# A change to a kernel

A Trainium2 kernel in raw Bass. Each change is traced through the code before it is run; then its result is given, and at the end why.

## The inputs

From the reference program:

~~~python
kernel_name = 'mk_adj_resnorm_d2_adj_768_4b7732'
~~~

The reference program's inputs, by name, type and shape:

~~~text
x: float32 [128, 64, 768]
adj: bool [128, 64, 64]
L0_gnn_W: float32 [12, 768, 64]
L0_gnn_b: float32 [64]
L0_gnn_w_src: float32 [12, 64, 1]
L0_gnn_w_dst: float32 [12, 64, 1]
L0_gnn_H_w: float32 [768, 768]
L0_gnn_H_b: float32 [768]
L1_gnn_Wq: float32 [768, 768]
L1_gnn_bq: float32 [768]
L1_gnn_Wk: float32 [768, 768]
L1_gnn_bk: float32 [768]
L1_gnn_Wv: float32 [768, 768]
L1_gnn_bv: float32 [768]
L1_gnn_Wf: float32 [768, 768]
L1_gnn_bf: float32 [768]
~~~

## The kernel

This version passes the check below. Parts that the changes do not touch are left out, as marked.

~~~python
from contextlib import ExitStack
import concourse.bass as bass
from concourse import mybir
F32 = mybir.dt.float32
F32R = mybir.dt.float32r
U8 = mybir.dt.uint8
U16 = mybir.dt.uint16
I32 = mybir.dt.int32
ALU = mybir.AluOpType
ACT = mybir.ActivationFunctionType
AX_X = mybir.AxisListType.X
P = 128
NODES = 64
D = 768
KC = D // P
HALF = D // 2
HEADS0, E0 = 12, 64
HEADS1, E1 = 6, 128
SCALE1 = float(1.0 / (E1 ** 0.5))
LEAKY = 0.2
MASKED0 = -999.0
MASKED1 = -9000000000000000.0
EPS = 1e-5
RSQRT_SEED = float(0x5F3759DF)
GT = 2
GN = GT * P
def banks(ps):
    return ps[:, :, 0:HALF]
def per_head(sb, heads):
    return sb.rearrange("p (a m) -> p a m", a=heads)
def over(col, heads, n):
    return col.unsqueeze(2).to_broadcast([col.shape[0], heads, n])
def rsqrt_seed(dve, var, v, y, seed, eps, done):
    done(dve.tensor_scalar(v, var, eps, None, ALU.add))
    done(dve.tensor_single_scalar(seed, v.bitcast(I32), 1, ALU.arith_shift_right))
    done(dve.tensor_scalar(y.bitcast(I32), seed, -1.0, RSQRT_SEED, ALU.mult, ALU.add))
def rsqrt_round(dve, v, y, q, r, done):
    done(dve.tensor_tensor(q, y, y, ALU.mult))
    done(dve.tensor_tensor(q, q, v, ALU.mult))
    done(dve.tensor_scalar(r, q, 0.375, -1.25, ALU.mult, ALU.add))
    done(dve.tensor_tensor(r, r, q, ALU.mult))
    done(dve.scalar_tensor_tensor(out=y, in0=r, scalar=1.875, in1=y, op0=ALU.add, op1=ALU.mult))
RSQRT_STEPS = 13
def product(pe, out, left, right):
    terms = [(c, a, b) for c in range(KC) for a, b in ((0, 0), (0, 1), (1, 0))]
    for n, (c, a, b) in enumerate(terms):
        ins = pe.matmul(out, left[a][c], right[b][c], start=(n == 0), stop=(n == len(terms) - 1))
    return ins
def identity(pool, ident, ones, sem_ones, sem_ident):
    pool.wait_ge(sem_ones, 1)
    pool.affine_select(out=ident, in_=ones, compare_op=ALU.is_equal, fill=0.0, base=0,
                       pattern=[[-1, P]], channel_multiplier=1).then_inc(sem_ident, 1)
def two_graph_layers(nc, x, adj, W0, b0, w_src, w_dst, H_t, H_b, Wq, bq, Wk, bk, Wv, bv, Wf, bf, out):
    NT = x.shape[0] // P
    NG = x.shape[0] // GN
    HB = HEADS0 // 2
    EW = E0 + 1
    BLK = 512
    PAIRS = HEADS1 // 2
    PN = 2 * GT
    EARLY = 6
    PREFETCH = 14
    feat_rows = nc.dram_tensor("feat_scratch", list(x.shape), F32).ap()
    gate_rows = nc.dram_tensor("gate_scratch", list(x.shape), F32).ap()
    dst_rows = nc.dram_tensor("dst_scratch", [2, P * HEADS0], F32).ap()
    def tiles(a):
        return a.rearrange("(t p) d -> t p d", p=P)
    def groups(a):
        return a.rearrange("(g t p) d -> g p t d", t=GT, p=P)
    x_t, adj_t, feat_t, gate_t = tiles(x), tiles(adj), tiles(feat_rows), tiles(gate_rows)
    x_g, adj_g, out_g = groups(x), groups(adj), groups(out)
    with ExitStack() as ctx:
        def sem(name):
            return ctx.enter_context(nc.semaphore(name))
        base = -(-nc.sbuf_base // 32) * 32
        def at(offset, name, shape, dt=F32):
            return nc.alloc_sbuf_tensor_at(name, shape, dt, offset=base + offset)
        MAT = KC * D * 4
        wq_hi, wq_lo, wk_hi, wk_lo = (at(n * MAT, name, [P, KC, D], F32R)
# ... lines 80 to 85 left out
        wq_raw, wk_raw, wv_raw, wf_raw = (at(n * MAT, name, [P, KC, D])
                                          for n, name in ((1, "wq_raw"), (3, "wk_raw"), (5, "wv_raw"), (7, "wf_raw")))
        feat_first = at(0, "feat_first", [P, GT, D])
        gate_first = at(GT * D * 4, "gate_first", [P, GT, D])
        BOTH = 8 * MAT
        ident = at(BOTH, "ident", [P, P])
# ... lines 92 to 96 left out
        S = BOTH + 800 + GT * D * 4
        xT = at(S, "xT", [P, 2, 2, KC, P], F32R)
        xT_raw = at(S, "xT_raw", [P, 2, 2, KC, P])
        planes = at(3 * MAT + 4 * D * 4, "planes", [P, 2, D], U16)
        planesT = at(3 * MAT + 5 * D * 4, "planesT", [P, 2, D], U16)
        wsrc_all = at(S + 12288, "wsrc_all", [P, D])
        wdst_all = at(S + 15360, "wdst_all", [P, D])
# ... lines 104 to 137 left out
        feat_in = at(S + 24512, "feat_in", [P, D])
        gate_in = at(S + 27584, "gate_in", [P, D])
# ... lines 140 to 145 left out
        with ExitStack() as banks0:
            ps_hg = banks0.enter_context(nc.psum_tensor("ps_hg", [P, 3 * BLK], F32))
            ps_t = banks0.enter_context(nc.psum_tensor("ps_t", [P, 2, BLK], F32))
            ps_pv = banks0.enter_context(nc.psum_tensor("ps_pv", [P, 2, BLK], F32))
        ps_k, ps_s, ps_pt, ps_c, ps_a0, ps_a1, ps_a2, ps_q = (
            ctx.enter_context(nc.psum_tensor(name, [P, BLK], F32))
# ... lines 152 to 162 left out
        x_in, xT_done, split_done, turned, joined, hi_done, lo_done = (
            sem(n) for n in ("x_in", "xT_done", "split_done", "turned", "joined", "hi_done", "lo_done"))
        adj_in = [sem(f"adj_in{s}") for s in range(4)]
        h_done, g_done, pt_done, pv_done = (sem(n) for n in ("h_done", "g_done", "pt_done", "pv_done"))
        tanh_done, h_copied, mask_done, thdst_done, thsrc_done, dst_done, src_done = (
            sem(n) for n in ("tanh_done", "h_copied", "mask_done", "thdst_done", "thsrc_done", "dst_done", "src_done"))
# ... lines 169 to 173 left out
        z_done, gate_done, feat_stored, gate_stored = (
            sem(n) for n in ("z_done", "gate_done", "feat_stored", "gate_stored"))
        w1_in = [sem(f"w1_in{n}") for n in range(4 * KC)]
# ... lines 177 to 181 left out
        fg_first = [sem(f"fg_first{t}") for t in range(GT)]
# ... lines 183 to 195 left out
        def graph(g):
            return slice(g * NODES, (g + 1) * NODES)
        def copy_block(copy, buf, t, g, signal):
            s = graph(g)
            out_ = probs1T[s, buf, :, s].rearrange("p (h t) n -> p h t n", t=GT)[:, :, t, :]
            src_ = ps_pt[t * NODES:(t + 1) * NODES, 0:2 * P].rearrange("p (h n) -> p h n", h=2)[:, :, s]
            copy(out_, src_).then_inc(signal, 1)
        w0_chunks = [(src_, c, raw[:, c, cols], w0_hi[:, c, cols], w0_lo[:, c, cols])
                     for src_, raw, cols in ((W0, w0_raw, slice(0, D)), (H_t, w0_raw, slice(D, 2 * D))) for c in range(KC)]
        w1_chunks = [(src_, c, raw[:, c, :], hi[:, c, :], lo[:, c, :])
                     for src_, raw, hi, lo in ((Wq, wq_raw, wq_hi, wq_lo), (Wk, wk_raw, wk_hi, wk_lo),
                                               (Wv, wv_raw, wv_hi, wv_lo), (Wf, wf_raw, wf_hi, wf_lo))
                     for c in range(KC)]
        EARLY_W1 = 2 * KC
        def load_chunk(sp, chunk, signal):
            src_, c, raw, _, _ = chunk
            sp.dma_start(raw, src_[c * P:(c + 1) * P, :]).then_inc(signal, 16)
        def w0_round(act, n):
            _, _, raw, hi, _ = w0_chunks[n]
            act.wait_ge(w0_in[n], 16)
            act.copy(hi, raw).then_inc(w0_rounded, 1)
        def w0_rest(dve, n):
            _, _, raw, hi, lo = w0_chunks[n]
            dve.wait_ge(w0_rounded, n + 1)
            dve.tensor_tensor(lo, raw, hi.bitcast(F32), ALU.subtract).then_inc(w0_ready, 1)
        def w1_round(act, n):
            _, _, raw, hi, _ = w1_chunks[n]
            act.wait_ge(w1_in[n], 16)
            act.copy(hi, raw).then_inc(w1_rounded, 1)
        def w1_rest(dve, n):
            _, _, raw, hi, lo = w1_chunks[n]
            dve.wait_ge(w1_rounded, n + 1)
            dve.tensor_tensor(lo, raw, hi.bitcast(F32), ALU.subtract).then_inc(w1_ready, 1)
        @block.sync
        def _(sp):
            def load_x(T):
                sp.dma_start(x_tok[:, :], x_t[T]).then_inc(x_in, 16)
            def load_adj(T):
                sp.dma_start(adj_u8[:, T % 4, :], adj_t[T]).then_inc(adj_in[T % 4], 16)
            def store_gate(T):
                sp.wait_ge(gate_done, 2 * (T + 1))
                sp.dma_start(gate_t[T], gate[:, :]).then_inc(gate_stored, 16)
            def store_feat(T):
                sp.wait_ge(elu_done, T + 1)
                rows = feat_t[T].rearrange("(g n) (half f) -> half n g f", g=2, half=2)
                for half in range(2):
                    sp.dma_start(rows[half], feat[graph(half), :].rearrange("n (g f) -> n g f", g=2)).then_inc(feat_stored, 16)
            def spread_dst(T):
                sp.wait_ge(dst_done, T + 1)
                if T >= 1:
                    sp.wait_ge(sum_done, T)
                sp.dma_start(dst_rows[T % 2].rearrange("(p a) -> p a", p=P), dst[:, :]).then_inc(dst_stored, 16)
                sp.wait_ge(dst_stored, 16 * (T + 1))
                for g in range(2):
                    sp.dma_start(dst_all[graph(g), :],
                                 dst_rows[T % 2][g * D:(g + 1) * D].partition_broadcast(NODES)).then_inc(dst_in, 16)
            def turn_x(T):
                sp.wait_ge(split_done, T - 1)
                if T >= 3:
                    sp.wait_ge(joined, T - 2)
                sp.dma_start_transpose(planesT.rearrange("p h (c n) -> p (h c) n", n=P),
                                       planes.rearrange("p h (c d) -> p (h c) d", d=P)).then_inc(turned, 16)
            load_x(0)
            sp.dma_start(b_less1[:, :], b0.partition_broadcast(P)).then_inc(b_in, 16)
            for n in range(KC):
                load_chunk(sp, w0_chunks[n], w0_in[n])
            sp.wait_ge(xT_done, 1)
            load_x(1)
            for n in range(KC, 2 * KC):
                load_chunk(sp, w0_chunks[n], w0_in[n])
            for T in range(2):
                load_adj(T)
            for out_, row, signal in ((wdst_all, w_dst, wdst_in), (Hb_less1, H_b, Hb_in), (wsrc_all, w_src, wsrc_in)):
                sp.dma_start(out_[:, :], row.partition_broadcast(P)).then_inc(signal, 16)
            sp.wait_ge(xT_done, 2)
            load_x(2)
            for T in range(NT):
                if T >= 1:
                    store_gate(T - 1)
                if T + 2 < NT:
                    turn_x(T + 2)
                    if T + 3 < NT:
                        load_x(T + 3)
                    sp.wait_ge(mask_done, T + 1)
                    load_adj(T + 2)
                spread_dst(T)
                if T >= 2:
                    store_feat(T - 2)
                if T == EARLY - 1:
                    sp.dma_start(x1_tok[0][:, :, :], x_g[0]).then_inc(x1_in[0], 16)
                    for t in range(GT):
                        sp.wait_ge(feat_stored, 32 * (t + 1))
                        sp.wait_ge(gate_stored, 16 * (t + 1))
                        sp.dma_start(feat_first[:, t, :], feat_t[t]).then_inc(fg_first[t], 16)
                        sp.dma_start(gate_first[:, t, :], gate_t[t]).then_inc(fg_first[t], 16)
                if T == NT - 1:
                    sp.wait_ge(joined, NT - 2)
                    for n in range(EARLY_W1 - 2, EARLY_W1):
                        load_chunk(sp, w1_chunks[n], w1_in[n])
                if PREFETCH <= T < PREFETCH + EARLY_W1 - 2:
                    n = T - PREFETCH
                    if n == 0:
                        sp.wait_ge(gated_done, GT)
                        sp.wait_ge(mixed, GT)
                    load_chunk(sp, w1_chunks[n], w1_in[n])
            sp.wait_ge(split_done, NT - 2)
            sp.dma_start(adj1_u8[:, 0], adj_g[0]).then_inc(adj1_in[0], 16)
            sp.dma_start(adj1_u8[:, 1], adj_g[1]).then_inc(adj1_in[1], 16)
            for col, bias in ((bq_col, bq), (bk_col, bk), (bv_col, bv)):
                sp.dma_start(col[:, :], bias).then_inc(cols_in, 16)
            sp.wait_ge(g_done, NT)
            for n in range(EARLY_W1, 4 * KC):
                load_chunk(sp, w1_chunks[n], w1_in[n])
            store_gate(NT - 1)
            store_feat(NT - 2)
            def feat_and_gate(G, t):
                sp.wait_ge(feat_stored, 32 * (GT * G + t + 1))
                sp.wait_ge(gate_stored, 16 * (GT * G + t + 1))
                sp.dma_start(feat_in[:, :], feat_t[GT * G + t]).then_inc(fg_in, 16)
                sp.dma_start(gate_in[:, :], gate_t[GT * G + t]).then_inc(fg_in, 16)
            sp.wait_ge(src_done, NT)
            sp.wait_ge(z_done, NT)
# ... lines 318 to 320 left out
            store_feat(NT - 1)
            sp.wait_ge(gate_stored, 16 * NT)
            sp.dma_start(bf_all[:, :], bf.partition_broadcast(P)).then_inc(bf_in, 16)
            sp.wait_ge(mixed, GT + 1)
# ... lines 325 to 338 left out
                    feat_and_gate(G + 2, 1)
            for s in range(2):
                sp.wait_ge(stored[s], 16 * GT * (NG // 2))
        @block.gpsimd
        def _(pool):
            pool.memset(ones[:, :], 1.0).then_inc(memsets, 1)
            identity(pool, ident[:, :], ones[:, :], memsets, ident_ok)
            def split_x(T):
                pool.wait_ge(x_in, 16 * (T + 1))
                if T >= 3:
                    pool.wait_ge(turned, 16 * (T - 2))
                pool.tensor_copy(planes[:, :, :],
                                 x_tok[:, :].bitcast(U16).rearrange("p (d h) -> p h d", h=2)).then_inc(split_done, 1)
            pool.wait_ge(b_in, 16)
            pool.tensor_scalar(b_less1[:, :], b_less1[:, :], -1.0, None, ALU.add).then_inc(memsets, 1)
            def gated(G, t, feat_, gate_):
                pool.wait_ge(x1_in[G % 2], 16 * (G // 2 + 1))
                if G == 0:
                    pool.wait_ge(fg_first[t], 32)
                else:
                    pool.wait_ge(fg_in, 32 * (GT * (G - 1) + t + 1))
                pool.tensor_tensor(feat_, feat_, x1_tok[G % 2][:, t, :], ALU.subtract).then_inc(delta_done, 1)
                pool.wait_ge(delta_done, GT * G + t + 1)
                pool.tensor_tensor(feat_, feat_, gate_, ALU.mult).then_inc(gated_done, 1)
            for T in range(NT):
                if T + 2 < NT:
                    split_x(T + 2)
                if T == 0:
                    pool.wait_ge(wsrc_in, 16)
                pool.wait_ge(thdst_done, T + 1)
                pool.wait_ge(ident_ok, 1)
                if T >= 1:
                    pool.wait_ge(src_done, T)
                pool.tensor_tensor(th_src[:, :], th[:, :], wsrc_all[:, :], ALU.mult).then_inc(thsrc_done, 1)
                if EARLY <= T < EARLY + GT:
                    t = T - EARLY
                    gated(0, t, feat_first[:, t, :], gate_first[:, t, :])
            pool.wait_ge(src_done, NT)
            pool.wait_ge(split_done, NT - 2)
            pool.memset(probs1T[:, :, :, :], 0.0).then_inc(bd_zero, 1)
            for t in range(GT):
                gated(1, t, feat_in[:, :], gate_in[:, :])
            pool.wait_ge(bf_in, 16)
            for G in range(NG):
                s = G % 2
                pool.wait_ge(x1T_done, 3 * (G + 1))
                for t in range(GT):
                    pool.tensor_tensor(x1_tok[s][:, t, :], x1_tok[s][:, t, :], bf_all[:, :], ALU.add).then_inc(biased, 1)
                if 1 <= G < NG - 1:
                    for t in range(GT):
                        gated(G + 1, t, feat_in[:, :], gate_in[:, :])
        @block.scalar
        def _(act):
            def round_x(T):
                if T < 2:
                    act.wait_ge(xT_done, T + 1)
                    act.copy(xT[:, T % 2, 0, :, :].rearrange("p (b c) n -> p b (c n)", b=2),
                             banks(ps_t)).then_inc(hi_done, 1)
                    return
                act.wait_ge(turned, 16 * (T - 1))
                act.wait_ge(g_done, T - 1)
                act.copy(xT_raw[:, T % 2, 1].rearrange("p c n -> p (c n)").bitcast(U16).rearrange("p (d h) -> p h d", h=2),
                         planesT[:, :, :]).then_inc(joined, 1)
                act.wait_ge(joined, T - 1)
                act.copy(xT[:, T % 2, 0, :, :], xT_raw[:, T % 2, 1, :, :]).then_inc(hi_done, 1)
            def copy_probs(T):
                act.wait_ge(pt_done, T + 1)
                if T >= 1:
                    act.wait_ge(pv_done, T)
                for parity in range(2):
                    for g in range(2):
                        out_ = probsT[graph(g), :, :].rearrange("p (b c two) n -> p b c two n", b=2, two=2)
                        pair = banks(ps_t)[graph(parity), :, :].rearrange("p b (c n) -> p b c n", c=KC // 2)
                        ins = act.copy(out_[:, :, :, parity, :], pair[:, :, :, graph(g)])
                ins.then_inc(ptc_done, 1)
            def gate_of(T):
                act.wait_ge(z_done, T + 1)
                act.activation(gate[:, :], gate[:, :], ACT.Tanh, scale=0.5).then_inc(gate_done, 1)
                act.wait_ge(gate_done, 2 * T + 1)
                act.activation(gate[:, :], gate[:, :], ACT.Copy, scale=0.5, bias=0.5).then_inc(gate_done, 1)
            def mask_of(T):
                act.wait_ge(adj_in[T % 4], 16 * (T // 4 + 1))
                if T >= 2:
                    act.wait_ge(masked_done, T - 1)
                act.activation(not_adj[:, T % 2, :], adj_u8[:, T % 4, :], ACT.Copy, scale=-1.0, bias=1.0).then_inc(mask_done, 1)
            def tanh_h(T):
                act.wait_ge(h_done, T + 1)
                if T >= 1:
                    act.wait_ge(thdst_done, T)
                    act.wait_ge(thsrc_done, T)
                act.activation(th[:, :], ps_hg[:, 0:D], ACT.Tanh).then_inc(tanh_done, 1)
            def exp_scores(T):
                act.wait_ge(shift_done, T + 1)
                act.activation(probs[:, :], logits[:, :], ACT.Exp).then_inc(exp_done, 1)
            def elu_exp(T):
                act.wait_ge(att_done, T + 1)
                if T >= 1:
                    act.wait_ge(feat_stored, 32 * T)
                act.activation(feat[:, :], att[:, :], ACT.Relu, scale=-1.0, bias=-1.0).then_inc(relu_done, 1)
                act.wait_ge(relu_done, T + 1)
                act.activation(feat[:, :], feat[:, :], ACT.Exp, scale=-1.0).then_inc(eexp_done, 1)
            round_x(0)
            for n in range(2 * KC):
                w0_round(act, n)
            for T in range(NT):
                if T >= 2:
                    copy_probs(T - 2)
                if T >= 1:
                    gate_of(T - 1)
                if T == 0:
                    round_x(1)
                    tanh_h(0)
                    mask_of(0)
                    continue
                mask_of(T)
                if T + 1 < NT:
                    round_x(T + 1)
                tanh_h(T)
                if T >= 1:
                    exp_scores(T - 1)
                if T >= 2:
                    elu_exp(T - 2)
                if PREFETCH < T <= PREFETCH + EARLY_W1 - 2:
                    w1_round(act, T - PREFETCH - 1)
            for n in range(EARLY_W1 - 2, EARLY_W1):
                w1_round(act, n)
            def round_x1(G):
                for n in range(3):
                    act.wait_ge(x1T_done, 3 * G + n + 1)
                    act.copy(x1T_hi[:, 2 * n:2 * n + 2, :],
                             ps_x[n][:, :].rearrange("p (c n) -> p c n", c=2)).then_inc(x1hi_done, 1)
            def heads_out(dst_, ps, col, j, signal):
                for h in range(2):
                    a = 2 * j + h
                    act.activation(dst_[h], ps[:, h * GN:(h + 1) * GN], ACT.Identity,
                                   bias=col[:, a:a + 1]).then_inc(signal, 1)
            def bias_of_mask(G):
                act.wait_ge(adj1_in[G % 2], 16 * (G // 2 + 1))
                if G >= 1:
                    act.wait_ge(logit_done, PAIRS * G)
                act.activation(mask[:, :, :], adj1_u8[:, G % 2], ACT.Copy, scale=-MASKED1, bias=MASKED1).then_inc(bias_mask, 1)
            def q_out(G, j):
                act.wait_ge(q_done, PAIRS * G + j + 1)
                heads_out([qT[:, j % 2, h, :] for h in range(2)], ps_q, bq_col, j, q_copied)
            def k_out(G, j):
                act.wait_ge(k_done, PAIRS * G + j + 1)
                heads_out([kT[:, h, :] for h in range(2)], ps_k, bk_col, j, k_copied)
            def exps(G, j):
                act.wait_ge(max1_done, PAIRS * G + j + 1)
                for k in range(PN):
                    act.activation(scores_sb[:, k, :], scores_sb[:, k, :], ACT.Exp, bias=neg_max1[:, k:k + 1],
                                   accum_out=row_sum1[:, k:k + 1]).then_inc(exp1_done, 1)
            def value_out(G, k):
                n = v_order[k]
                act.wait_ge(v_done, 2 * GT * G + k + 1)
                act.copy(v_tok[:, n // 2, (n % 2) * HALF:(n % 2 + 1) * HALF],
                         ps_a[v_bank[k]][:, 0:HALF]).then_inc(v_copied, 1)
            def probs_out(G, j):
                act.wait_ge(pt1_done, PAIRS * G + j + 1)
                for g in range(2):
                    copy_block(act.copy, (G + j) % 2, 0, g, ptc_act)
            def context_hi(G, j):
                act.wait_ge(c_done, PAIRS * G + j + 1)
                heads_out([cT_hi[:, 2 * j + h, :] for h in range(2)], ps_ctx[j], bv_col, j, c_hi)
            act.wait_ge(g_done, NT)
            round_x1(0)
            copy_probs(NT - 2)
            gate_of(NT - 1)
            act.wait_ge(cols_in, 48)
            act.wait_ge(thsrc_done, NT)
# ... lines 509 to 514 left out
            elu_exp(NT - 2)
            copy_probs(NT - 1)
            for n in range(3, KC):
                w1_round(act, EARLY_W1 + n)
            for G in range(NG):
                if G >= 1:
# ... lines 521 to 532 left out
                if G == 0:
                    for n in range(KC, KC + 3):
                        w1_round(act, EARLY_W1 + n)
                k_out(G, 2)
                if G == 0:
# ... lines 538 to 543 left out
                if G == 0:
                    for n in range(KC + 3, 2 * KC):
                        w1_round(act, EARLY_W1 + n)
                    act.wait_ge(feat_stored, 32 * NT)
                    act.wait_ge(gate_stored, 16 * NT)
                context_hi(G, 0)
                probs_out(G, 2)
                value_out(G, 3)
                context_hi(G, 1)
                context_hi(G, 2)
                if G + 1 < NG:
                    round_x1(G + 1)
        @block.vector
        def _(dve):
            def rest_x(T):
                dve.wait_ge(hi_done, T + 1)
                if T < 2:
                    dve.tensor_tensor(xT[:, T % 2, 1, :, :].rearrange("p (b c) n -> p b (c n)", b=2), banks(ps_t),
                                      xT[:, T % 2, 0, :, :].bitcast(F32).rearrange("p (b c) n -> p b (c n)", b=2),
                                      ALU.subtract).then_inc(lo_done, 1)
                else:
                    dve.tensor_tensor(xT[:, T % 2, 1, :, :], xT_raw[:, T % 2, 1, :, :],
                                      xT[:, T % 2, 0, :, :].bitcast(F32), ALU.subtract).then_inc(lo_done, 1)
            def softmax_scores(T):
                dve.wait_ge(dst_in, 32 * (T + 1))
                dve.wait_ge(src_done, T + 1)
                if T >= 1:
                    dve.wait_ge(pt_done, T)
                dve.tensor_tensor(per_head(logits[:, :], HEADS0), dst_all[:, :].rearrange("p (m a) -> p a m", a=HEADS0),
                                  over(src[:, T % 2, :], HEADS0, NODES), ALU.add).then_inc(sum_done, 1)
                dve.wait_ge(sum_done, T + 1)
                dve.scalar_tensor_tensor(out=logits[:, :], in0=logits[:, :], scalar=LEAKY, in1=logits[:, :],
                                         op0=ALU.mult, op1=ALU.max).then_inc(leaky_done, 1)
                dve.wait_ge(leaky_done, T + 1)
                dve.wait_ge(mask_done, T + 1)
                dve.copy_predicated(
                    per_head(logits[:, :], HEADS0),
                    not_adj[:, T % 2, :].unsqueeze(1).to_broadcast([P, HEADS0, NODES]),
                    masked[:, 0:1].unsqueeze(2).to_broadcast([P, HEADS0, NODES])).then_inc(masked_done, 1)
                dve.wait_ge(masked_done, T + 1)
                dve.tensor_reduce(neg_max[:, :], per_head(logits[:, :], HEADS0), AX_X, ALU.max,
                                  negate=True).then_inc(max_done, 1)
                dve.wait_ge(max_done, T + 1)
                dve.tensor_tensor(per_head(logits[:, :], HEADS0), per_head(logits[:, :], HEADS0),
                                  over(neg_max[:, :], HEADS0, NODES), ALU.add).then_inc(shift_done, 1)
            def dst_scores(T):
                dve.wait_ge(tanh_done, T + 1)
                dve.tensor_tensor(th_dst[:, :], th[:, :], wdst_all[:, :], ALU.mult).then_inc(thdst_done, 1)
                dve.wait_ge(thdst_done, T + 1)
                if T >= 1:
                    dve.wait_ge(dst_stored, 16 * T)
                dve.tensor_reduce(dst[:, :], per_head(th_dst[:, :], HEADS0), AX_X, ALU.add).then_inc(dst_done, 1)
            def attention(T):
                pv = ps_pv[:, :, 0:HB * EW].rearrange("p b (a e) -> p b a e", e=EW)
                dve.wait_ge(pv_done, T + 1)
                dve.reciprocal(row_inv[:, :, :], pv[:, :, :, E0]).then_inc(inv_done, 1)
                dve.wait_ge(inv_done, T + 1)
                dve.tensor_tensor(att[:, :].rearrange("p (b a e) -> p b a e", b=2, e=E0), pv[:, :, :, 0:E0],
                                  row_inv[:, :, :].unsqueeze(3).to_broadcast([P, 2, HB, E0]),
                                  ALU.mult).then_inc(att_done, 1)
            def bias_h(T):
                dve.wait_ge(h_done, T + 1)
                dve.wait_ge(tanh_done, T + 1)
                if T >= 2:
                    dve.wait_ge(pv_done, T - 1)
                dve.tensor_tensor(h_one[:, T % 2, :, 0:E0], per_head(ps_hg[:, 0:D], HEADS0),
                                  b_less1[:, :].unsqueeze(1).to_broadcast([P, HEADS0, E0]),
                                  ALU.add).then_inc(h_copied, 1)
            def src_scores(T):
                dve.wait_ge(thsrc_done, T + 1)
                dve.tensor_reduce(src[:, T % 2, :], per_head(th_src[:, :], HEADS0), AX_X, ALU.add).then_inc(src_done, 1)
            def bias_g(T):
                dve.wait_ge(g_done, T + 1)
                if T >= 1:
                    dve.wait_ge(gate_stored, 16 * T)
                dve.tensor_tensor(gate[:, :], ps_hg[:, D:2 * D], Hb_less1[:, :], ALU.add).then_inc(z_done, 1)
            def elu(T):
                dve.wait_ge(eexp_done, T + 1)
                dve.scalar_tensor_tensor(out=feat[:, :], in0=att[:, :], scalar=-1.0, in1=feat[:, :],
                                         op0=ALU.max, op1=ALU.add).then_inc(elu_done, 1)
            def counted(signal, start):
                n = [start]
                def done(ins):
                    n[0] += 1
                    ins.then_inc(signal, 1)
                    dve.wait_ge(signal, n[0])
                return done
            def rstd_start(signal, count):
                done = counted(signal, count * RSQRT_STEPS)
                rsqrt_seed(dve, mean_var[:, :, 1], var[:, :], rstd[:, :], seed[:, :], EPS, done)
                rsqrt_round(dve, var[:, :], rstd[:, :], sq[:, :], tmp[:, :], done)
            def rstd_end(signal, count):
                rsqrt_round(dve, var[:, :], rstd[:, :], sq[:, :], tmp[:, :], counted(signal, count * RSQRT_STEPS + 8))
            def mix(G, t, feat_):
                x_ = x1_tok[G % 2][:, t, :]
                dve.wait_ge(gated_done, GT * G + t + 1)
                dve.scalar_tensor_tensor(out=x_, in0=x_, scalar=2.0, in1=feat_, op0=ALU.mult,
                                         op1=ALU.add).then_inc(mixed, 1)
                dve.wait_ge(mixed, GT * G + t + 1)
                for n in range(2):
                    ins = dve.bn_stats(stats[:, t, n, :], x1_tok[G % 2][:, t, n * HALF:(n + 1) * HALF])
                ins.then_inc(in_stat, 1)
            def input_moments(G):
                dve.wait_ge(in_stat, GT * (G + 1))
                for t in range(GT):
                    dve.bn_aggr(mean_var[:, t, :], stats[:, t]).then_inc(in_mv, 1)
                dve.wait_ge(in_mv, GT * (G + 1))
            def input_norm(G):
                for t in range(GT):
                    dve.tensor_scalar(x1_tok[G % 2][:, t, :], x1_tok[G % 2][:, t, :], mean_var[:, t, 0:1],
                                      rstd[:, t:t + 1], ALU.subtract, ALU.mult).then_inc(x1_ready, 1)
# ... lines 655 to 662 left out
            for T in range(NT):
                if T == 0:
                    bias_h(0)
                    dve.wait_ge(wdst_in, 16)
                    dst_scores(0)
                    src_scores(0)
                    dve.wait_ge(Hb_in, 16)
                    bias_g(0)
                    continue
                softmax_scores(T - 1)
                if T + 1 < NT:
                    rest_x(T + 1)
                dst_scores(T)
                if T >= 2:
                    attention(T - 2)
                bias_h(T)
                src_scores(T)
                bias_g(T)
                if T >= 2:
                    elu(T - 2)
                if EARLY + 1 <= T < EARLY + 1 + GT:
                    t = T - EARLY - 1
                    mix(0, t, feat_first[:, t, :])
                elif T == EARLY + 1 + GT:
                    input_moments(0)
                    rstd_start(in_newton, 0)
                elif T == EARLY + 2 + GT:
                    rstd_end(in_newton, 0)
                    input_norm(0)
                if PREFETCH < T <= PREFETCH + EARLY_W1 - 2:
                    w1_rest(dve, T - PREFETCH - 1)
            for n in range(EARLY_W1 - 2, EARLY_W1):
                w1_rest(dve, n)
            def rest_x1(G):
                for n in range(3):
                    dve.wait_ge(x1hi_done, 3 * G + n + 1)
                    dve.tensor_tensor(x1T_lo[:, 2 * n:2 * n + 2, :],
                                      ps_x[n][:, :].rearrange("p (c n) -> p c n", c=2),
                                      x1T_hi[:, 2 * n:2 * n + 2, :].bitcast(F32), ALU.subtract).then_inc(x1lo_done, 1)
            def logits_of(G, j):
                dve.wait_ge(s_done, PAIRS * G + j + 1)
                if j == 0:
                    dve.wait_ge(bias_mask, G + 1)
                else:
                    dve.wait_ge(pt1_done, PAIRS * G + j)
                dve.scalar_tensor_tensor(
# ... lines 709 to 714 left out
            def normalise(G, j):
                dve.wait_ge(exp1_done, PN * (PAIRS * G + j + 1))
                dve.reciprocal(row_inv1[:, :], row_sum1[:, :]).then_inc(inv1_done, 1)
                dve.wait_ge(inv1_done, PAIRS * G + j + 1)
                dve.tensor_tensor(scores_sb[:, :, :], scores_sb[:, :, :], over(row_inv1[:, :], PN, NODES),
                                  ALU.mult).then_inc(probs_done, 1)
            def probs_out(G, j):
                dve.wait_ge(pt1_done, PAIRS * G + j + 1)
                for g in range(2):
                    copy_block(dve.tensor_copy, (G + j) % 2, 1, g, ptc_dve)
# ... lines 725 to 731 left out
            rest_x1(0)
            softmax_scores(NT - 1)
            attention(NT - 2)
            for n in range(3):
                w1_rest(dve, EARLY_W1 + n)
            elu(NT - 2)
            for n in range(3, KC):
                w1_rest(dve, EARLY_W1 + n)
            attention(NT - 1)
            for G in range(NG):
# ... lines 742 to 764 left out
                if G == 0:
                    mix(1, 1, feat_in[:, :])
                    input_moments(1)
                    rstd_start(in_newton, 1)
# ... lines 769 to 773 left out
                if G == 0:
                    for n in range(KC + 3, 2 * KC):
                        w1_rest(dve, EARLY_W1 + n)
                context_lo(G, 1)
                context_lo(G, 2)
# ... lines 779 to 793 left out
                rstd_start(newton, G)
                rstd_end(newton, G)
                for t in range(GT):
                    dve.tensor_scalar(x1_tok[G % 2][:, t, :], x1_tok[G % 2][:, t, :], mean_var[:, t, 0:1],
                                      rstd[:, t:t + 1], ALU.subtract, ALU.mult).then_inc(norm_done, 1)
        @block.tensor
        def _(pe):
            def transpose_x(T):
                pe.wait_ge(x_in, 16 * (T + 1))
                if T == 1:
                    pe.wait_ge(lo_done, 1)
                for c in range(KC):
                    ins = pe.transpose(banks(ps_t)[:, c // 3, (c % 3) * P:(c % 3 + 1) * P],
                                       x_tok[:, c * P:(c + 1) * P], ident[:, :])
                ins.then_inc(xT_done, 1)
            def project(k, T):
                cols = slice(k * BLK, (k + 1) * BLK)
                left = [[xT[:, T % 2, part, c, :] for c in range(KC)] for part in range(2)]
                right = [[t[:, c, cols] for c in range(KC)] for t in (w0_hi, w0_lo)]
                for c in range(KC):
                    for n, (a, b) in enumerate(((0, 0), (0, 1), (1, 0))):
                        ins = pe.matmul(ps_hg[:, cols], left[a][c], right[b][c], start=(c == 0 and n == 0),
                                        stop=(c == KC - 1 and n == 2))
                return ins
            def project_first(at_chunk, parts):
                for c in range(KC):
                    pe.wait_ge(w0_ready, at_chunk + c + 1)
                    for cols, signal in parts:
                        for n, (a, b) in enumerate(((0, 0), (0, 1), (1, 0))):
                            ins = pe.matmul(ps_hg[:, cols], xT[:, 0, a, c, :], (w0_hi, w0_lo)[b][:, c, cols],
                                            start=(c == 0 and n == 0), stop=(c == KC - 1 and n == 2))
                        if c == KC - 1 and signal is not None:
                            ins.then_inc(signal, 1)
            def transpose_probs(T):
                pe.wait_ge(exp_done, T + 1)
                if T >= 1:
                    pe.wait_ge(ptc_done, T)
                for c in range(KC):
                    ins = pe.transpose(banks(ps_t)[:, c // 3, (c % 3) * P:(c % 3 + 1) * P],
                                       probs[:, c * P:(c + 1) * P], ident[:, :])
                ins.then_inc(pt_done, 1)
            def values(T):
                pe.wait_ge(ident_ok, 1)
                pe.wait_ge(ptc_done, T + 1)
                if T >= 1:
                    pe.wait_ge(att_done, T)
                for k in range(HB):
                    for g in range(2):
                        for half in range(2):
                            a = half * HB + k
                            ins = pe.matmul(ps_pv[graph(half), g, k * EW:(k + 1) * EW], probsT[graph(g), a, :],
                                            h_one[graph(g), T % 2, a, :], start=True, stop=True)
                ins.then_inc(pv_done, 1)
            pe.wait_ge(ident_ok, 1)
            transpose_x(0)
            pe.wait_ge(lo_done, 1)
            project_first(0, ((slice(0, BLK), None), (slice(BLK, D), None)))
            transpose_x(1)
            project_first(KC, ((slice(D, 2 * BLK), h_done), (slice(2 * BLK, 3 * BLK), g_done)))
            for T in range(1, NT):
                pe.wait_ge(lo_done, T + 1)
                pe.wait_ge(h_copied, T)
                project(0, T)
                pe.wait_ge(z_done, T)
                project(1, T).then_inc(h_done, 1)
                if T >= 2:
                    values(T - 2)
                project(2, T).then_inc(g_done, 1)
                transpose_probs(T - 1)
            def transpose_x1(G):
                pe.wait_ge(x1_ready, GT * (G + 1))
                if G == 0:
                    pe.wait_ge(h_copied, NT)
                for n in range(3):
                    if G == 0 and n == 2:
                        pe.wait_ge(z_done, NT)
                    for c in range(2):
                        for t in range(GT):
                            ins = pe.transpose(ps_x[n][:, c * GN + t * P:c * GN + (t + 1) * P],
                                               x1_tok[G % 2][:, t, (2 * n + c) * P:(2 * n + c + 1) * P], ident[:, :])
                    ins.then_inc(x1T_done, 1)
            def nodes(T, t):
                return [[a[:, c, t * P:(t + 1) * P] for c in range(KC)] for a in T]
            def weights(hi, lo, cols):
                return [[w[:, c, cols] for c in range(KC)] for w in (hi, lo)]
            x1T, cT = (x1T_hi, x1T_lo), (cT_hi, cT_lo)
            all_nodes = [[a[:, c, :] for c in range(KC)] for a in x1T]
            def heads(hi, lo, ps, j, signal):
                for h in range(2):
                    a = 2 * j + h
                    ins = product(pe, ps[:, h * GN:(h + 1) * GN], weights(hi, lo, slice(a * E1, (a + 1) * E1)), all_nodes)
                ins.then_inc(signal, 1)
            def query(G, j):
                if j > 0:
                    pe.wait_ge(q_copied, 2 * (PAIRS * G + j))
                heads(wq_hi, wq_lo, ps_q, j, q_done)
            def key(G, j):
                if j > 0:
                    pe.wait_ge(k_copied, 2 * (PAIRS * G + j))
                heads(wk_hi, wk_lo, ps_k, j, k_done)
# ... lines 894 to 921 left out
            def context(G, j):
                pe.wait_ge(ptc_act, 2 * (PAIRS * G + j + 1))
                pe.wait_ge(ptc_dve, 2 * (PAIRS * G + j + 1))
                pe.wait_ge(v_copied, 2 * GT * G + (2 if j == 0 else 4))
                if j == 1:
                    pe.wait_ge(c_lo, 2 * (PAIRS * G + 1))
# ... lines 928 to 934 left out
            def output(G, n):
# ... lines 936 to 949 left out
                ins.then_inc(o_done, 1)
            pe.wait_ge(w1_ready, EARLY_W1)
            transpose_x1(0)
            for G in range(NG):
# ... lines 954 to 986 left out
def kernel(x, adj, L0_gnn_W, L0_gnn_b, L0_gnn_w_src, L0_gnn_w_dst, L0_gnn_H_w, L0_gnn_H_b, L1_gnn_Wq, L1_gnn_bq,
# ... lines 988 to 991 left out
    B, N, _ = x.shape
    def head_columns(bias):
        return np.ascontiguousarray(np.asarray(bias).reshape(HEADS1, E1).T)
# ... lines 995 to 1009 left out
    args = [nc.dram_tensor(n, a.shape, mybir.dt.from_np(a.dtype), kind="ExternalInput").ap()
            for n, a in arrays.items()]
    args.append(nc.dram_tensor("out", (B * N, D), F32, kind="ExternalOutput").ap())
# ... lines 1013 to 1016 left out
~~~

## The check

Each version is built for the chip and then run in the instruction-level simulator with its race detector on. The run must end, and the outputs must be finite and agree with the reference within bounds. A version can fail by a data race, a semaphore race, a deadlock, NaN or inf, wrong values, a read of memory that it has not written, or a refusal by the build. The simulator fills memory that was never written with NaN and refuses most reads of bytes that still belong to an earlier tile.

## Change 1, to the kernel above

~~~diff
--- before.py
+++ after.py
@@ -58,8 +58,11 @@
     BLK = 512
     PAIRS = HEADS1 // 2
     PN = 2 * GT
-    EARLY = 6
-    PREFETCH = 14
+    TURNED = 3
+    EARLY = 5
+    MIX = EARLY + 3
+    PREFETCH = 16
+    LATE_W1 = 2
     feat_rows = nc.dram_tensor("feat_scratch", list(x.shape), F32).ap()
     gate_rows = nc.dram_tensor("gate_scratch", list(x.shape), F32).ap()
     dst_rows = nc.dram_tensor("dst_scratch", [2, P * HEADS0], F32).ap()
@@ -250,11 +253,15 @@
                     sp.dma_start(dst_all[graph(g), :],
                                  dst_rows[T % 2][g * D:(g + 1) * D].partition_broadcast(NODES)).then_inc(dst_in, 16)
             def turn_x(T):
-                sp.wait_ge(split_done, T - 1)
-                if T >= 3:
-                    sp.wait_ge(joined, T - 2)
+                sp.wait_ge(split_done, T - TURNED + 1)
+                if T > TURNED:
+                    sp.wait_ge(joined, T - TURNED)
                 sp.dma_start_transpose(planesT.rearrange("p h (c n) -> p (h c) n", n=P),
                                        planes.rearrange("p h (c d) -> p (h c) d", d=P)).then_inc(turned, 16)
+            def load_late():
+                sp.wait_ge(joined, NT - TURNED)
+                for n in range(EARLY_W1 - LATE_W1, EARLY_W1):
+                    load_chunk(sp, w1_chunks[n], w1_in[n])
             load_x(0)
             sp.dma_start(b_less1[:, :], b0.partition_broadcast(P)).then_inc(b_in, 16)
             for n in range(KC):
@@ -272,33 +279,36 @@
             for T in range(NT):
                 if T >= 1:
                     store_gate(T - 1)
-                if T + 2 < NT:
+                if TURNED <= T + 2 < NT:
                     turn_x(T + 2)
                     if T + 3 < NT:
                         load_x(T + 3)
+                if T + 2 < NT:
                     sp.wait_ge(mask_done, T + 1)
                     load_adj(T + 2)
                 spread_dst(T)
+                if T == 0:
+                    sp.wait_ge(xT_done, TURNED)
+                    load_x(TURNED)
+                if T == NT - 2:
+                    load_late()
                 if T >= 2:
                     store_feat(T - 2)
-                if T == EARLY - 1:
+                if T == EARLY:
                     sp.dma_start(x1_tok[0][:, :, :], x_g[0]).then_inc(x1_in[0], 16)
-                    for t in range(GT):
-                        sp.wait_ge(feat_stored, 32 * (t + 1))
-                        sp.wait_ge(gate_stored, 16 * (t + 1))
-                        sp.dma_start(feat_first[:, t, :], feat_t[t]).then_inc(fg_first[t], 16)
-                        sp.dma_start(gate_first[:, t, :], gate_t[t]).then_inc(fg_first[t], 16)
-                if T == NT - 1:
-                    sp.wait_ge(joined, NT - 2)
-                    for n in range(EARLY_W1 - 2, EARLY_W1):
-                        load_chunk(sp, w1_chunks[n], w1_in[n])
-                if PREFETCH <= T < PREFETCH + EARLY_W1 - 2:
+                elif EARLY < T <= EARLY + GT:
+                    t = T - EARLY - 1
+                    sp.wait_ge(feat_stored, 32 * (t + 1))
+                    sp.wait_ge(gate_stored, 16 * (t + 1))
+                    sp.dma_start(feat_first[:, t, :], feat_t[t]).then_inc(fg_first[t], 16)
+                    sp.dma_start(gate_first[:, t, :], gate_t[t]).then_inc(fg_first[t], 16)
+                elif PREFETCH <= T < PREFETCH + EARLY_W1 - LATE_W1:
                     n = T - PREFETCH
                     if n == 0:
                         sp.wait_ge(gated_done, GT)
                         sp.wait_ge(mixed, GT)
                     load_chunk(sp, w1_chunks[n], w1_in[n])
-            sp.wait_ge(split_done, NT - 2)
+            sp.wait_ge(split_done, NT - TURNED)
             sp.dma_start(adj1_u8[:, 0], adj_g[0]).then_inc(adj1_in[0], 16)
             sp.dma_start(adj1_u8[:, 1], adj_g[1]).then_inc(adj1_in[1], 16)
             for col, bias in ((bq_col, bq), (bk_col, bk), (bv_col, bv)):
@@ -345,23 +355,31 @@
             identity(pool, ident[:, :], ones[:, :], memsets, ident_ok)
             def split_x(T):
                 pool.wait_ge(x_in, 16 * (T + 1))
-                if T >= 3:
-                    pool.wait_ge(turned, 16 * (T - 2))
+                if T > TURNED:
+                    pool.wait_ge(turned, 16 * (T - TURNED))
                 pool.tensor_copy(planes[:, :, :],
                                  x_tok[:, :].bitcast(U16).rearrange("p (d h) -> p h d", h=2)).then_inc(split_done, 1)
+            def join_x(T):
+                pool.wait_ge(turned, 16 * (T - TURNED + 1))
+                pool.wait_ge(g_done, T - 1)
+                pool.tensor_copy(xT_raw[:, T % 2, 1].rearrange("p c n -> p (c n)").bitcast(U16).rearrange("p (d h) -> p h d", h=2),
+                                 planesT[:, :, :]).then_inc(joined, 1)
             pool.wait_ge(b_in, 16)
             pool.tensor_scalar(b_less1[:, :], b_less1[:, :], -1.0, None, ALU.add).then_inc(memsets, 1)
-            def gated(G, t, feat_, gate_):
+            def feat_less_x(G, t, feat_):
                 pool.wait_ge(x1_in[G % 2], 16 * (G // 2 + 1))
                 if G == 0:
                     pool.wait_ge(fg_first[t], 32)
                 else:
                     pool.wait_ge(fg_in, 32 * (GT * (G - 1) + t + 1))
                 pool.tensor_tensor(feat_, feat_, x1_tok[G % 2][:, t, :], ALU.subtract).then_inc(delta_done, 1)
+            def times_gate(G, t, feat_, gate_):
                 pool.wait_ge(delta_done, GT * G + t + 1)
                 pool.tensor_tensor(feat_, feat_, gate_, ALU.mult).then_inc(gated_done, 1)
             for T in range(NT):
-                if T + 2 < NT:
+                if TURNED <= T + 1 < NT:
+                    join_x(T + 1)
+                if TURNED <= T + 2 < NT:
                     split_x(T + 2)
                 if T == 0:
                     pool.wait_ge(wsrc_in, 16)
@@ -370,14 +388,17 @@
                 if T >= 1:
                     pool.wait_ge(src_done, T)
                 pool.tensor_tensor(th_src[:, :], th[:, :], wsrc_all[:, :], ALU.mult).then_inc(thsrc_done, 1)
-                if EARLY <= T < EARLY + GT:
-                    t = T - EARLY
-                    gated(0, t, feat_first[:, t, :], gate_first[:, t, :])
+                for t in range(GT):
+                    if T == MIX + 2 * t:
+                        feat_less_x(0, t, feat_first[:, t, :])
+                    elif T == MIX + 2 * t + 1:
+                        times_gate(0, t, feat_first[:, t, :], gate_first[:, t, :])
             pool.wait_ge(src_done, NT)
-            pool.wait_ge(split_done, NT - 2)
+            pool.wait_ge(split_done, NT - TURNED)
             pool.memset(probs1T[:, :, :, :], 0.0).then_inc(bd_zero, 1)
             for t in range(GT):
-                gated(1, t, feat_in[:, :], gate_in[:, :])
+                feat_less_x(1, t, feat_in[:, :])
+                times_gate(1, t, feat_in[:, :], gate_in[:, :])
             pool.wait_ge(bf_in, 16)
             for G in range(NG):
                 s = G % 2
@@ -386,21 +407,21 @@
                     pool.tensor_tensor(x1_tok[s][:, t, :], x1_tok[s][:, t, :], bf_all[:, :], ALU.add).then_inc(biased, 1)
                 if 1 <= G < NG - 1:
                     for t in range(GT):
-                        gated(G + 1, t, feat_in[:, :], gate_in[:, :])
+                        feat_less_x(G + 1, t, feat_in[:, :])
+                        times_gate(G + 1, t, feat_in[:, :], gate_in[:, :])
         @block.scalar
         def _(act):
             def round_x(T):
-                if T < 2:
+                if T < TURNED:
                     act.wait_ge(xT_done, T + 1)
+                    if T >= 2:
+                        act.wait_ge(g_done, T - 1)
                     act.copy(xT[:, T % 2, 0, :, :].rearrange("p (b c) n -> p b (c n)", b=2),
                              banks(ps_t)).then_inc(hi_done, 1)
-                    return
-                act.wait_ge(turned, 16 * (T - 1))
-                act.wait_ge(g_done, T - 1)
-                act.copy(xT_raw[:, T % 2, 1].rearrange("p c n -> p (c n)").bitcast(U16).rearrange("p (d h) -> p h d", h=2),
-                         planesT[:, :, :]).then_inc(joined, 1)
-                act.wait_ge(joined, T - 1)
-                act.copy(xT[:, T % 2, 0, :, :], xT_raw[:, T % 2, 1, :, :]).then_inc(hi_done, 1)
+                else:
+                    act.wait_ge(joined, T - TURNED + 1)
+                    act.wait_ge(g_done, T - 1)
+                    act.copy(xT[:, T % 2, 0, :, :], xT_raw[:, T % 2, 1, :, :]).then_inc(hi_done, 1)
             def copy_probs(T):
                 act.wait_ge(pt_done, T + 1)
                 if T >= 1:
@@ -441,26 +462,26 @@
             for n in range(2 * KC):
                 w0_round(act, n)
             for T in range(NT):
-                if T >= 2:
-                    copy_probs(T - 2)
-                if T >= 1:
-                    gate_of(T - 1)
                 if T == 0:
                     round_x(1)
                     tanh_h(0)
                     mask_of(0)
                     continue
+                if T <= 2:
+                    round_x(T + 1)
+                if T >= 2:
+                    copy_probs(T - 2)
+                if 3 <= T < NT - 1:
+                    round_x(T + 1)
+                gate_of(T - 1)
                 mask_of(T)
-                if T + 1 < NT:
-                    round_x(T + 1)
                 tanh_h(T)
-                if T >= 1:
-                    exp_scores(T - 1)
+                exp_scores(T - 1)
                 if T >= 2:
                     elu_exp(T - 2)
-                if PREFETCH < T <= PREFETCH + EARLY_W1 - 2:
+                if PREFETCH < T <= PREFETCH + EARLY_W1 - LATE_W1:
                     w1_round(act, T - PREFETCH - 1)
-            for n in range(EARLY_W1 - 2, EARLY_W1):
+            for n in range(EARLY_W1 - LATE_W1, EARLY_W1):
                 w1_round(act, n)
             def round_x1(G):
                 for n in range(3):
@@ -557,7 +578,7 @@
         def _(dve):
             def rest_x(T):
                 dve.wait_ge(hi_done, T + 1)
-                if T < 2:
+                if T < TURNED:
                     dve.tensor_tensor(xT[:, T % 2, 1, :, :].rearrange("p (b c) n -> p b (c n)", b=2), banks(ps_t),
                                       xT[:, T % 2, 0, :, :].bitcast(F32).rearrange("p (b c) n -> p b (c n)", b=2),
                                       ALU.subtract).then_inc(lo_done, 1)
@@ -603,7 +624,6 @@
                                   ALU.mult).then_inc(att_done, 1)
             def bias_h(T):
                 dve.wait_ge(h_done, T + 1)
-                dve.wait_ge(tanh_done, T + 1)
                 if T >= 2:
                     dve.wait_ge(pv_done, T - 1)
                 dve.tensor_tensor(h_one[:, T % 2, :, 0:E0], per_head(ps_hg[:, 0:D], HEADS0),
@@ -669,29 +689,31 @@
                     dve.wait_ge(Hb_in, 16)
                     bias_g(0)
                     continue
-                softmax_scores(T - 1)
                 if T + 1 < NT:
                     rest_x(T + 1)
+                softmax_scores(T - 1)
+                if T == 1:
+                    bias_h(T)
                 dst_scores(T)
                 if T >= 2:
                     attention(T - 2)
-                bias_h(T)
+                    bias_h(T)
                 src_scores(T)
                 bias_g(T)
                 if T >= 2:
                     elu(T - 2)
-                if EARLY + 1 <= T < EARLY + 1 + GT:
-                    t = T - EARLY - 1
-                    mix(0, t, feat_first[:, t, :])
-                elif T == EARLY + 1 + GT:
+                for t in range(GT):
+                    if T == MIX + 2 * (t + 1):
+                        mix(0, t, feat_first[:, t, :])
+                if T == MIX + 2 * GT + 1:
                     input_moments(0)
                     rstd_start(in_newton, 0)
-                elif T == EARLY + 2 + GT:
+                elif T == MIX + 2 * GT + 2:
                     rstd_end(in_newton, 0)
                     input_norm(0)
-                if PREFETCH < T <= PREFETCH + EARLY_W1 - 2:
+                if PREFETCH < T <= PREFETCH + EARLY_W1 - LATE_W1:
                     w1_rest(dve, T - PREFETCH - 1)
-            for n in range(EARLY_W1 - 2, EARLY_W1):
+            for n in range(EARLY_W1 - LATE_W1, EARLY_W1):
                 w1_rest(dve, n)
             def rest_x1(G):
                 for n in range(3):
@@ -800,8 +822,8 @@
         def _(pe):
             def transpose_x(T):
                 pe.wait_ge(x_in, 16 * (T + 1))
-                if T == 1:
-                    pe.wait_ge(lo_done, 1)
+                if T >= 1:
+                    pe.wait_ge(lo_done, T)
                 for c in range(KC):
                     ins = pe.transpose(banks(ps_t)[:, c // 3, (c % 3) * P:(c % 3 + 1) * P],
                                        x_tok[:, c * P:(c + 1) * P], ident[:, :])
@@ -853,13 +875,19 @@
             for T in range(1, NT):
                 pe.wait_ge(lo_done, T + 1)
                 pe.wait_ge(h_copied, T)
+                pe.wait_ge(tanh_done, T)
                 project(0, T)
+                if T + 1 < TURNED:
+                    transpose_x(T + 1)
+                if T == 2:
+                    transpose_probs(0)
                 pe.wait_ge(z_done, T)
                 project(1, T).then_inc(h_done, 1)
                 if T >= 2:
                     values(T - 2)
                 project(2, T).then_inc(g_done, 1)
-                transpose_probs(T - 1)
+                if T >= 2:
+                    transpose_probs(T - 1)
             def transpose_x1(G):
                 pe.wait_ge(x1_ready, GT * (G + 1))
                 if G == 0:
~~~

### Trace

1. The hunks, in order.
- Constants: TURNED=3, EARLY=5, MIX=8, PREFETCH=16, LATE_W1=2.
- SP: `turn_x` counts from tile 3, `load_late` is new, `load_x(3)` stays at T=0 but moves behind `xT_done` 3, and the first feat/gate loads move to T=6,7.
- Pool: `join_x` takes the planesT→xT_raw copy from ACT, and `gated` is split in two.
- ACT: `round_x` takes ps_t for T<3, with a new loop order.
- DVE: `rest_x` goes first, `bias_h` loses its `tanh_done` wait, and `bias_h(1)` precedes `dst_scores(1)`. The mix steps are respaced.
- PE: `transpose_x(2)` is added, `tanh_done` is waited for, and `transpose_probs(0)` moves to T=2.

2. Is x_tok overwritten early? `load_x(2)` follows `xT_done` 2, and `load_x(3)` follows `sp.wait_ge(xT_done, TURNED)`. At SP T=1, `turn_x(3)` waits split_done 1, so `load_x(4)` follows the Pool read of tile 3. At T=2, split_done 2 precedes `load_x(5)`. The last split is tile NT-1, count NT-3, which matches `split_done, NT - TURNED`. Closed.

3. planes and planesT. Tile 4: `split_x(4)` waits turned 16, so transpose 3 has read planes. `turn_x(4)` waits split_done 2 and joined 1, so planesT has been read. `join_x(3)` waits turned 16 = 16*(3-3+1). The transposes are serialised by joined, so `turned` never mixes two in flight. The last join gives joined = NT-3.

4. May Pool write xT_raw? Its slot T%2, part 1 aliases the lo half of tile T-2. For tile 3, `pool.wait_ge(g_done, T - 1)` is g_done 2, so `project(2,1)` has completed. PE had itself waited lo_done 2, so `rest_x(1)` is ordered too. ACT then waits joined 1, and `rest_x(3)` waits hi_done 4. The operands are U16 SBUF on GpSimd, with no PSUM access, so they are legal.

5. ps_t with the third direct tile. PE T=1 runs `project(0,1)`, then `transpose_x(2)` waits x_in 48 and lo_done 2, so the reads of tile 1 are over. `round_x(2)` waits xT_done 3 and g_done 1, which frees xT slot 0. `transpose_probs(0)` runs at PE T=2 after lo_done 3, so DVE has finished ps_t. At the end of that trip `transpose_probs(1)` waits ptc_done 1. No overwrite.

6. Could the new order deadlock?
- SP T=0 waits xT_done 3, which needs PE T=1 with h_copied 1, tanh_done 1 and lo_done 2. `spread_dst(0)` was issued before it, so `softmax_scores(0)` is fed.
- ACT T=1 does `round_x(2)`, `gate_of(0)`, `mask_of(1)`, `tanh_h(1)`. h_done 2 needs z_done 1 from DVE T=0.
- DVE T=1: `rest_x(2)` has hi_done 3, then softmax, `bias_h(1)`, `dst_scores(1)`. `bias_g(1)` waits gate_stored 16, from SP T=1.
- ACT T=2: `round_x(3)` waits joined 1, from Pool T=2 after turned 16 (SP T=1) and g_done 2 (PE T=1). It is not held by anything later on ACT.
- DVE T=2: `softmax_scores(1)` waits pt_done 1, which PE gives after `project(0,2)`, before z_done 2. `values(0)` needs `copy_probs(0)`, next on ACT.
- A middle trip, T=8: ACT runs `copy_probs(6)` then `round_x(9)`, needing joined 6 from Pool T=8's `join_x(9)`. That needs g_done 8 from PE T=7 and turned 96 from SP T=7. No cycle.
- At T=NT-2, `load_late` waits joined NT-3, from Pool in that same trip, after g_done NT-2. The printed loops do not lock.

7. Late weights. Chunks 10 and 11 are wk_raw c=4,5 at 3*MAT+4*D*4 and 5*D*4, exactly planes and planesT (3072 bytes each). `sp.wait_ge(joined, NT - TURNED)` closes both. Chunks 0..9 load at T=16..25 and are rounded at T=17..26, so NT must be at least 27. NT is `x.shape[0] // P`, 8192 // 128 = 64 by the printed input shapes, so this holds.

8. The first group. SP T=6,7 load feat_first behind feat_stored 32 and 64. Pool subtracts at T=8,10 and multiplies at T=9,11 with a delta_done wait. DVE mixes at T=10,12 behind gated_done, with moments at T=13 and the norm at T=14. SP T=16 waits gated_done 2 and mixed 2 before loading the first weight chunk, whose rounding on ACT at T=17 overwrites feat_first. Closed.

9. `bias_h` lost `dve.wait_ge(tanh_done, T + 1)`. Can PE overwrite ps_hg under the ACT read? `project(0, T)` now follows `pe.wait_ge(tanh_done, T)`, and after the loop h_copied NT follows `dst_scores(NT-1)`, which waits tanh_done NT. The write side is closed.

10. What of two engines reading one bank? `tanh_h` reads `ps_hg[:, 0:D]`, columns 0..767: banks 0 and 1, all four quadrants. `bias_h` reads the same columns on DVE. For T>=2 `bias_h` follows `dst_scores(T)`, so tanh_done T+1 orders them.

At T=0, DVE runs `bias_h(0)` first, waiting only h_done 1; ACT's `tanh_h(0)` waits h_done 1 as well. At T=1, `bias_h(1)` precedes `dst_scores(1)` and waits h_done 2, the same as `tanh_h(1)`. Nothing orders either pair.

The Trainium skill, on its PSUM page, states that a ScalarE read against a VectorE read of one bank and quadrant raises PSUM_COLLISION and mostly returns wrong data. At T=0 ACT has already passed `round_x(1)` when h_done arrives, so the two reads are released by one event and likely overlap. At T=0 the deleted wait was the only edge.

11. Do other printed ACT/DVE pairs share a bank and quadrant? `copy_block` reads ps_pt by t: ACT has partitions 0..63 and DVE 64..127, so different quadrants. `rest_x` and `rest_x1` wait for ACT's copies. `bias_g(T)` shares bank 1 with tanh but follows `src_scores(T)`, hence thsrc_done and tanh_done. Step 10 is the only exposed pair. context, context_lo, kernel, logits_of, output, scores, transpose_probs1 and value are at least partly left out, and nothing is assumed of them.

12. Weighing. Slots, counts and waits of the turned tiles close, and no deadlock appears. One fault remains: unordered ACT and DVE reads of ps_hg banks 0 and 1 at T=0 and T=1, met very early. It is a read-read pair, so no bytes change, and a detector that looks only for writes would let it through. As a PSUM bank conflict it counts. The forecast is a data race of that kind, with considerable doubt over whether read against read is reported.

Verdict before the run: it fails with a data race (chance of passing: 48 in 100).

### Result

The version failed with a data race.

~~~text
PsumBankConflict: PSUM bank conflict (core 0): Activation READ(ps_hg) and the earlier DVE READ(ps_hg) both use PSUM bank 0, partitions 0-31, and nothing orders them: the earlier instruction is DVE instruction #17 and engine Activation is only synchronized with DVE instructions through #15.
Prior Instruction I-6856 : DVE TensorTensor wait:S[h_done]>=1 out=[dt.float32@h_one_88_set:[[1560, 128], [65, 12], [1, 64]]] in=[dt.float32@ps_hg_set:[[1536, 128], [1, 768]], dt.float32@b_less1_100_set:[[64, 128], [0, 12], [1, 64]]] op=AluOpType.add  update:S[h_copied]++1
Current Instruction I-2876 : ACT Activation wait:S[h_done]>=1 out=[dt.float32@th_82_set:[[768, 128], [1, 768]]] in=[dt.float32@ps_hg_set:[[1536, 128], [1, 768]], 0, 1, 0] func=ActivationFunctionType.Tanh  update:S[tanh_done]++1
~~~

## Trying a fix

Step 10 found this fault. The DVE TensorTensor (#17, update `h_copied`) is `bias_h(0)` and the Activation Tanh is `tanh_h(0)`; both wait only `h_done` 1 before reading `ps_hg` bank 0. `bias_h` needs its deleted `tanh_done` wait, which also orders `bias_h(1)`.

~~~diff
--- before.py
+++ after.py
@@ -625,4 +625,5 @@
             def bias_h(T):
                 dve.wait_ge(h_done, T + 1)
+                dve.wait_ge(tanh_done, T + 1)
                 if T >= 2:
                     dve.wait_ge(pv_done, T - 1)
~~~

With `tanh_done` T + 1 awaited, each DVE read of `ps_hg` in `bias_h` follows the Tanh on ACT. `tanh_h(T)` needs only `h_done` and the DVE and Pool work of trip T - 1, so no cycle arises, `bias_h(1)` included. Counts and tile slots stay as they were. The remaining risk is a later fault in the reordered loops, or at the left-out lines, that the early stop concealed. Chance of passing: 84 in 100.

The patched version passed the check.

The run confirms that this one wait is enough for the check; the patched version was not run on a chip. It cures the fault, giving up only the overlap of `bias_h` with the tanh at T=0 and T=1. By the code `pe.wait_ge(tanh_done, T)` is now redundant. "`tanh_h(T)` needs only" is too narrow: `tanh_h(1)` also follows `round_x(2)`, which waits xT_done 3, and from T=2 to NT-2 `tanh_h(T)` follows `round_x(T + 1)`, which waits for the `join_x(T + 1)` of Pool's own trip T. No cycle results.

## Why change 1 failed

The rule comes from the Trainium skill's PSUM page: two engines may not use one PSUM bank and quadrant at the same time, and a pair of reads counts. Before the change, the DVE wait for `tanh_done` kept the two reads apart; the PE wait that the change added guards only the next write of `ps_hg`.

On a chip, overlapping reads here would be harmed: the page measured PSUM_COLLISION, status 1004 and mostly wrong data. This kernel on a chip: not run.

The trace in hindsight. The forecast before the change was run was right, and by the real cause. Step 10 decided it.

Step 6 is false in its middle trip. "needing joined 6" should be 7, since `T - TURNED + 1` is 9-3+1, and "turned 96" should be 112, which is 16*7. Its finding of no cycle survives, and the patched version ran to its end.

Step 10's "ACT has already passed `round_x(1)` when h_done arrives" was a guess: no printed line orders h_done 1 after it, and part of DVE's code ahead of the loop is left out. The finding needs only the missing edge.

The result settles step 12's doubt: the checker does report read against read. The trace named no second fault, and the patched version showed none.

To carry over. When a wait moves from a reader to the next writer of a PSUM tile, check whether it also kept two engines' reads of the same bank and quadrant apart. Check the first trips separately where the change reorders them.
